# A change to a kernel

A Trainium2 kernel in raw Bass. Each change is traced through the code before it is run; then its result is given, and at the end why.

## The inputs

From the reference program:

~~~python
kernel_name = 'mk_macaron_d1_jaxref_r8_ff24c4'
~~~

The reference program's inputs, by name, type and shape:

~~~text
L0_attn_hidden_states: float32 [1, 2048, 256]
L0_attn_in_proj_w: float32 [256, 1344]
L0_attn_conv_w: float32 [768, 4]
L0_attn_conv_b: float32 [768]
L0_attn_A_log: float32 [64]
L0_attn_D: float32 [64]
L0_attn_dt_bias: float32 [64]
L0_attn_norm_w: float32 [512]
L0_attn_out_proj_w: float32 [512, 256]
L0_ffn_lut: float32 [16]
L0_ffn_gate_idx: int32 [688, 256]
L0_ffn_up_idx: int32 [688, 256]
L0_ffn_down_idx: int32 [256, 688]
~~~

## The kernel

This version passes the check below. Parts that the changes do not touch are left out, as marked.

~~~python
import math
from contextlib import ExitStack
import concourse.bass as bass
from concourse import mybir
F32 = mybir.dt.float32
F32R = mybir.dt.float32r
BF16 = mybir.dt.bfloat16
I32 = mybir.dt.int32
ALU = mybir.AluOpType
ACT = mybir.ActivationFunctionType
P = 128
L = 2048
HID = 256
KC = HID // P
TILES = L // P
GT = 4
GROUPS = TILES // GT
GN = GT * P
FF = 688
FCH = 6
FLAST = FF - 5 * P
LUT = 16
INTER = 512
HEADS = 64
PD = INTER // HEADS
NS = 128
KCONV = 4
CONV = INTER + 2 * NS
PROJ = 2 * INTER + 2 * NS + HEADS
PCH = 11
XCH = CONV // P
Q = 32
NB = P // Q
PARTS = 3
# ... lines 35 to 38 left out
HG = 16
# ... lines 40 to 45 left out
def split_mm(pe, out, w_hi, w_lo, x_hi, x_lo, start, stop):
    pe.matmul(out, w_hi, x_hi, start=start, stop=False)
    pe.matmul(out, w_hi, x_lo, start=False, stop=False)
    return pe.matmul(out, w_lo, x_hi, start=False, stop=stop)
def build_masks(pool, T, built):
    m_seg, m_end, m_row, tri, below = T["m_seg"], T["m_end"], T["m_row"], T["tri"], T["below"]
    pool.memset(m_end[:, :, :], 1.0).then_inc(built, 1)
    pool.memset(m_row[:, :, :, :], 1.0).then_inc(built, 1)
    pool.memset(tri[:, :], 1.0).then_inc(built, 1)
    pool.wait_ge(built, 3)
    n = 3
    for b in range(NB):
        r = slice(Q * b, Q * b + Q)
        pool.affine_select(out=tri[r, :], in_=tri[r, :], compare_op=ALU.is_ge, fill=0.0, base=0, pattern=[[1, Q]],
                           channel_multiplier=-1).then_inc(built, 1)
        pool.wait_ge(built, n + 1)
        n += 1
    K = PARTS * Q
    pool.tensor_scalar(below[:, :], tri[:, :], -1.0, 1.0, ALU.mult, ALU.add).then_inc(built, 1)
    pool.wait_ge(built, n + 1)
    pool.tensor_tensor(m_seg[:, :, :], tri[0:K, :].unsqueeze(2).broadcast_to([K, Q, Q]),
                       below[0:K, :].unsqueeze(1).broadcast_to([K, Q, Q]), ALU.mult).then_inc(built, 1)
    n += 2
    ends = m_end[:, 0:NB, :]
    pool.affine_select(out=ends, in_=ends, compare_op=ALU.is_gt, fill=0.0, base=0, pattern=[[0, NB], [-1, P]],
                       channel_multiplier=1).then_inc(built, 1)
    pool.wait_ge(built, n + 1)
    pool.affine_select(out=ends, in_=ends, compare_op=ALU.is_gt, fill=0.0, base=Q, pattern=[[Q, NB], [0, P]],
                       channel_multiplier=-1).then_inc(built, 1)
    pool.wait_ge(built, n + 2)
    rows = m_row[:, :, :, :]
    pool.affine_select(out=rows, in_=rows, compare_op=ALU.is_ge, fill=0.0, base=0, pattern=[[0, 2], [Q, NB], [1, Q]],
                       channel_multiplier=-1).then_inc(built, 1)
    pool.wait_ge(built, n + 3)
    block_rows = m_row[:, 0, :, :]
    pool.affine_select(out=block_rows, in_=block_rows, compare_op=ALU.is_ge, fill=0.0, base=0,
                       pattern=[[-Q, NB], [0, Q]], channel_multiplier=1).then_inc(built, 1)
# ... lines 83 to 89 left out
def build_front(nc, T, A, norm):
    with ExitStack() as ctx:
        sb = lambda n, s, d=F32: ctx.enter_context(nc.sbuf_tensor(n, s, d))
        ps = lambda n, s: ctx.enter_context(nc.psum_tensor(n, s, F32))
        sem = lambda n: ctx.enter_context(nc.semaphore(n))
# ... lines 95 to 112 left out
        bank = ((gate[0][:, :], gate[1][:, :], up[0][:, :]), (up[1][:, :], flat(down[0]), flat(down[1])))
        vec_in, x0_in, x_in, win_in, wout_in, *gu_in = map(sem, (
            "vec_in", "x0_in", "x_in", "win_in", "wout_in", "gu_in0", "gu_in1", "gu_in2", "gu_in3"))
        dn_in, ident_ok, half_ok, entry_ok, zeroed, hz, two_ok, lut_ok, table_ok = map(sem, (
            "dn_in", "ident_ok", "half_ok", "entry_ok", "zeroed", "hz", "two_ok", "lut_ok", "table_ok"))
        mask_ok, amask_ok, used_ok, aused_ok, evac_ok, split_hi, wout_s = map(sem, (
            "mask_ok", "amask_ok", "used_ok", "aused_ok", "evac_ok", "split_hi", "wout_s"))
        gate_ok, up_ok, silu_ok, h_ok, h_hi, h_lo, down_ok, res_ok, stored = map(sem, (
            "gate_ok", "up_ok", "silu_ok", "h_ok", "h_hi", "h_lo", "down_ok", "res_ok", "stored"))
        win, wout, wgu, wd, x_res = T["win"], T["wout"], T["wgu"], T["wd"], T["x_res"]
# ... lines 123 to 135 left out
        def _(sp):
# ... lines 137 to 139 left out
            sp.dma_start(T["x_res"][:, 0:GT, :], x_in_dram[:, 0:GT, :]).then_inc(x0_in, 16)
# ... lines 141 to 143 left out
            sp.dma_start(T["x_res"][:, GT:, :], x_in_dram[:, GT:, :]).then_inc(x_in, 16)
# ... lines 145 to 196 left out
        def _(dve):
# ... lines 198 to 240 left out
            for g in range(GROUPS):
# ... lines 242 to 266 left out
                for j in range(GT // 2):
                    dve.wait_ge(down_ok, g * (GT // 2) + j + 1)
                    xt = x_res[:, g * GT + 2 * j:g * GT + 2 * j + 2, :].rearrange("p t c -> p (t c)")
                    dve.scalar_tensor_tensor(xt, flat(down[j]), 0.5, xt, ALU.mult, ALU.add).then_inc(res_ok, 1)
        @block.scalar
        def _(act):
# ... lines 273 to 287 left out
            def evac(unit):
                act.wait_ge(aused_ok, unit + 1)
                for hl in range(2):
                    half = slice(H64 * hl, H64 * hl + H64)
                    if unit < QTR:
                        r = slice(H64 * (unit % 2), H64 * (unit % 2) + H64)
                        for b, cols in columns(unit):
                            ins = act.activation(wgu[r, hl, unit // 2, :, :].rearrange("p c n -> p (c n)")[:, cols],
                                                 b[half, 0:cols.stop - cols.start], ACT.Copy)
                    else:
                        d = unit - QTR
                        for e in range(2 if d < FCH - 1 else 2 - hl):
                            at = HID * e if d < FCH - 1 else 0
                            ins = act.activation(wd[H64 * e:H64 * e + H64, hl, d, :], down_bank(d)[half, at:at + HID], ACT.Copy)
                ins.then_inc(evac_ok, 1)
# ... lines 303 to 318 left out
            for g in range(GROUPS):
                for c in range(FCH):
                    r = rows(c)
                    act.wait_ge(gate_ok, g * FCH + c + 1)
                    act.activation(sg[c % 2][0:r, :], gate[c % 2][0:r, :], ACT.Silu).then_inc(silu_ok, 1)
# ... lines 324 to 326 left out
                    act.activation(hT[0:r, 0, c, :], h[0:r, :], ACT.Copy).then_inc(h_hi, 1)
# ... lines 328 to 337 left out
                    if g == 2 and c == 4:
                        act.wait_ge(wout_s, 4)
                        act.activation(wout[:, 0, :, :], wout_raw[:, :, :], ACT.Copy).then_inc(split_hi, 1)
                norm.act_hi(act, g + 1)
        @block.tensor
        def _(pe):
            x_hi, x_lo = norm.xT[:, 0], norm.xT[:, 1]
            def lookup(unit, first=0, last=PAIRS):
# ... lines 346 to 356 left out
                for p in (*range(1, PAIRS), 0)[first:last]:
# ... lines 358 to 364 left out
                    for b, cols in columns(unit):
                        ins = pe.matmul(b[:, 0:cols.stop - cols.start], table[:, p, :, :].rearrange("p a c -> p (a c)"),
                                        mask[:, cols], start=p == 1, stop=p == 0)
                    ins.then_inc(used_ok if p else aused_ok, 1)
# ... lines 369 to 375 left out
            for g in range(GROUPS):
                for c in range(FCH):
# ... lines 378 to 382 left out
                    for dst, wc, done in parts:
                        for kc in range(KC):
                            if wc == 0:
                                norm.pe_ready(pe, g, kc)
                            last = split_mm(pe, dst[:, :], wgu[:, 0, kc, wc, :], wgu[:, 1, kc, wc, :],
                                            x_hi[:, kc, norm.tokens(g)], x_lo[:, kc, norm.tokens(g)],
                                            kc == 0, kc == KC - 1)
                            if kc == KC - 1:
                                last.then_inc(done, 1)
# ... lines 392 to 403 left out
                for n, (j, t, chunks) in enumerate(parts):
                    if n < GT // 2 and g:
                        pe.wait_ge(res_ok, (g - 1) * (GT // 2) + j + 1)
                    tok = slice(P * (2 * j + t), P * (2 * j + t) + P)
                    for c in chunks:
                        if n == 0 or n == 2:
                            pe.wait_ge(h_lo, g * FCH + c + 1)
                        last = down_mm(pe, down[j][:, t, :], hT, wd, c, tok)
                    if t:
                        last.then_inc(down_ok, 1)
class Norm:
    def __init__(self, nc, ctx, T, tag, side="left", sems=None, banks=True):
        sb = lambda n, s, d=F32: ctx.enter_context(nc.sbuf_tensor(tag + n, s, d, side=side))
        sem = lambda n: (sems or ctx).enter_context(nc.semaphore(tag + n))
        self.T = T
# ... lines 419 to 425 left out
        self.pt = [ctx.enter_context(nc.psum_tensor(f"{tag}pt{k}", [P, GN], F32)) for k in range(KC)] if banks else None
        self.stat_ok, self.mv_ok, self.ve_ok, self.rstd_ok = map(sem, ("stat_ok", "mv_ok", "ve_ok", "rstd_ok"))
        self.xn_ok, self.pt_ok, self.hi_ok, self.lo_ok = map(sem, ("xn_ok", "pt_ok", "hi_ok", "lo_ok"))
        self.stat_seen = sem("stat_seen")
# ... lines 430 to 436 left out
    def dve_stats(self, dve, g):
        for t in range(GT):
            dve.bn_stats(self.stats[:, t, :], self.rows(g, t)).then_inc(self.stat_ok, 1)
        dve.wait_ge(self.stat_ok, (g + self.base) * GT + GT)
# ... lines 441 to 443 left out
        dve.wait_ge(self.mv_ok, (g + self.base) * GT + GT)
# ... lines 445 to 456 left out
    def pe_transpose(self, pe, g):
        pe.wait_ge(self.xn_ok, (g + self.base) * GT + GT)
        pe.wait_ge(self.lo_ok, (g + self.base) * KC + KC)
        for kc in range(KC):
            for t in range(GT):
                last = pe.transpose(self.pt[kc][:, P * t:P * t + P], self.xn[:, t, P * kc:P * kc + P],
                                    self.T["ident"][:, :])
        last.then_inc(self.pt_ok, 1)
    def act_hi(self, act, g):
        act.wait_ge(self.pt_ok, g + self.base + 2)
        for kc in range(KC):
            act.activation(self.xT[:, 0, kc, self.tokens(g)], self.pt[kc][:, :], ACT.Copy).then_inc(self.hi_ok, 1)
    def dve_lo(self, dve, g):
        for kc in range(KC):
            dve.wait_ge(self.hi_ok, (g + self.base) * KC + kc + 1)
# ... lines 472 to 475 left out
def build_in_proj(nc, T, norm):
    with ExitStack() as ctx:
        sb = lambda n, s, d=F32: ctx.enter_context(nc.sbuf_tensor(n, s, d))
        sem = lambda n: ctx.enter_context(nc.semaphore(n))
        norm.base = GROUPS
        HALO = KCONV - 1
        H = GN // 2
        HT = H // P
# ... lines 484 to 490 stand in the diff
        cw, cb = T["conv_w"], T["conv_b"]
        u, ln = (dl[:, n, :, :, :].rearrange("p b t h -> p (b t h)") for n in range(2))
        rest, rest_t = ln, ln.rearrange("p (t h) -> p t h", h=HEADS)
        raw = T["w"][:, 0:2, :].rearrange("p a t -> p (a t)")
        e = T["w"][:, 2:4, :].rearrange("p a t -> p (a t)")
# ... lines 496 to 502 stand in the diff
        def quarter(src, q):
            bank_q = src[q // 2][:, q % 2 * HT * P:q % 2 * HT * P + HT * P].rearrange("p (t c) -> p t c", t=HT)
            return bank_q.rearrange("p t (k h) -> p k t h", k=2)
# ... lines 506 to 517 stand in the diff
        @block.vector
        def _(dve):
            dve.tensor_scalar(cw[:, :, :], cw[:, :, :], MUP_X, None, ALU.mult).then_inc(w_ok, 1)
            dve.memset(pre[:, :, 0:HALO], 0.0).then_inc(carry_ok, XCH)
# ... lines 522 to 524 left out
            for g in range(GROUPS):
# ... lines 526 to 528 left out
                for n, x in enumerate(CONVS):
                    if not ahead and n == 0:
                        dve.wait_ge(eA_ok, 1)
                        dve.tensor_scalar(A_col[:, :], A_col[:, :], -1.0, None, ALU.mult).then_inc(A_ok, 1)
# ... lines 533 to 542 left out
                    if not ahead and n == 3:
                        dve.wait_ge(hi_ok, GROUPS)
                        for q in range(GROUPS):
                            dve.tensor_tensor(by_token(rest_t, q), quarter(norm.pt, q), by_token(ab[:, 0, :, :], q),
                                              ALU.subtract).then_inc(rest_ok, 1)
                    if not ahead and n == 4:
                        dve.wait_ge(hi_ok, GROUPS + 1)
                        dve.wait_ge(rest_ok, GROUPS)
                        dve.tensor_tensor(rest[:, :], rest[:, :], part(1), ALU.subtract).then_inc(rest_ok, 1)
                    dve.wait_ge(ev_ok, AT[g, 4 + x] + 1)
# ... lines 553 to 562 left out
        def _(pool):
            norm.pool_rstd(pool, LAST)
            for g in range(LAST):
                if g == 0:
                    pool.memset(T["xbd"][:, :, :, :], 0.0).then_inc(T["blank"], 1)
                for n, x in enumerate(CONVS):
                    pool.wait_ge(tap_ok, (g * XCH + n + 1) * HALO)
                    pool.tensor_copy(pre[:, x, 0:HALO], pre[:, x, GN:GN + HALO]).then_inc(carry_ok, 1)
            pool.wait_ge(tr_dt, 2)
            pool.memset(T["w"][:, :, :], 0.0).then_inc(T["blank"], 1)
        @block.scalar
        def _(act):
            act.wait_ge(w_ok, 1)
            def silu(g, n):
                act.wait_ge(tap_ok, (g * XCH + n + 1) * HALO)
                dst = conv_out(g, CONVS[n])
                act.activation(dst, dst, ACT.Silu).then_inc(silu_ok, 1)
            def evac(g, c):
                n = AT[g, c]
                act.wait_ge(mm_ok, n + 1)
                src = bank[n % 4][:, :]
                if c < 4:
                    act.activation(zs[:, g, c, :], src, ACT.Silu, scale=MUP_Z).then_inc(ev_ok, 1)
                elif c < 4 + XCH:
                    x = c - 4
                    act.wait_ge(carry_ok, g * XCH + CONVS.index(x) + 1 if g else XCH)
                    act.activation(pre[:, x, HALO:HALO + GN], src, ACT.Copy)
                    act.activation(conv_out(g, x), src.rearrange("p (t c) -> p t c", c=P), ACT.Identity,
                                   scale=cw[:, x, HALO:HALO + 1], bias=cb[:, x:x + 1]).then_inc(ev_ok, 1)
                else:
                    for k, r in halves:
                        act.activation(raw[r, H * g:H * g + H], src[r, H * k:H * k + H], ACT.Identity,
                                       bias=T["dt_b"][r, 0:1]).then_inc(raw_ok, 1)
                    act.wait_ge(raw_ok, 2 * g + 2)
# ... lines 597 to 646 stand in the diff
                sp.wait_ge(hi_ok, part + GROUPS)
                for b in range(NB):
                    sp.dma_start(T["abk"][Q * part:Q * part + Q, b, :, :], ab[Q * b:Q * b + Q, part, :, :]
                                 ).then_inc(T["abk_in"], 16)
        @block.tensor
        def _(pe):
            x_hi, x_lo = norm.xT[:, 0], norm.xT[:, 1]
            for n, (g, c) in enumerate(ORDER):
                if n >= 4:
                    pe.wait_ge(ev_ok, n - 3)
                for kc in range(KC):
                    if (g, c) in ((g, CONV_C[0]), (LAST, DT)):
                        norm.pe_ready(pe, g, kc)
                    ins = split_mm(pe, bank[n % 4][:, :], win[:, 0, kc, c, :], win[:, 1, kc, c, :],
                                   x_hi[:, kc, norm.tokens(g)], x_lo[:, kc, norm.tokens(g)], kc == 0, kc == KC - 1)
# ... lines 662 to 668 stand in the diff
                                           T["ident"][:, :])
                    ins.then_inc(tr_dt, 1)
                    pe.wait_ge(by_head, 1)
                    pe.wait_ge(norm.lo_ok, 2 * GROUPS * KC + KC)
                    for t in range(GROUPS * HT):
# ... lines 674 to 679 stand in the diff
        ps = lambda n, s: ctx.enter_context(nc.psum_tensor(n, s, F32))
        sem = lambda n: ctx.enter_context(nc.semaphore(n))
# ... lines 682 to 690 stand in the diff
        bg = [sb(f"bg_{b}", [P, 2 * P + Q]) for b in range(2)]
        gs = [sb(f"gs_{b}", [P, Q]) for b in range(2)]
        tmp, y, yf, sq, u = (sb(n, [P, INTER]) for n in ("tmp", "y", "yf", "sq", "u"))
        ssum = sb("ssum", [P, 2, P])
        ve, eps, rstd = sb("ve_y", [P, 1]), sb("eps", [P, 1]), sb("rstd_y", [P, 1])
        uh = sb("uh", [P, 2, 4, P], F32R)
        seg = [ps(f"seg{b}", [P, IU, HEADS]) for b in range(2)]
        XB, BG, new, prior = ps("XB", [P, INTER]), ps("BG", [P, GN]), ps("new", [P, INTER]), ps("prior", [P, INTER])
        intra, yo = ps("intra", [P, NB, HG, PD]), ps("yo", [P, INTER])
# ... lines 700 to 706 stand in the diff
            "gate_ok", "up_ok", "silu_ok", "h_ok", "h_hi", "h_lo", "down_ok", "sum_ok"))
        hT, h, sg, wgu, wd = T["f2_hT"], T["f2_h"], (T["f2_sg0"], T["f2_sg1"]), T["wgu"], T["wd"]
        norm.pt = [t[:, :, :].rearrange("p a c -> p (a c)") for t in seg]
        gate, up = (BG[:, :], XB[:, :]), (new[:, :], prior[:, :])
        down = (intra[:, :, :, :].rearrange("p b h d -> p (b h d)"), yo[:, :])
        LAST = TILES - 1
# ... lines 713 to 719 stand in the diff
                eng.wait_ge(s[name], value)
        def steps():
            for c in range(TILES + 2):
                yield c, c - 1, c - 2, c < TILES, 0 <= c - 1 < TILES, c >= 2
        def heads(ap):
            return ap.rearrange("p (h d) -> p h d", d=PD)
# ... lines 726 to 728 left out
        def _(sp):
            sp.wait_ge(s["yf_ok"], 4 * 12)
            sp.wait_ge(s["from_ok"], 12)
            for name in ("wgu", "wd"):
                chip = T[name][tuple([slice(None)] * len(T[name].shape))].bitcast(F32)
# ... lines 734 to 736 left out
            for g in range(GROUPS):
                sp.wait_ge(sum_ok, (g + 1) * (GT // 2))
                sp.dma_start(dst[:, g * GT:g * GT + GT, :], x_res[:, g * GT:g * GT + GT, :]).then_inc(stored, 16)
            sp.wait_ge(stored, 16 * GROUPS)
        @block.tensor
        def _(pe):
            def segments(a, n):
# ... lines 744 to 748 left out
                if n == 0:
                    for i in range(NB + 1):
                        for part in range(PARTS):
                            ins = pe.matmul(out[:, i, :], T["m_end"][:, i, :], ab[:, part, a, :], start=part == 0,
                                            stop=part == PARTS - 1)
                else:
                    for i in range(IU):
                        for b in range(NB):
                            ins = pe.matmul(out[Q * b:Q * b + Q, i, :], T["m_seg"][:, IU * (n - 1) + i, :],
# ... lines 758 to 763 stand in the diff
                elif c:
                    wait(pe, "t2_ok", TILES)
                    wait(pe, "y1_ok", TILES)
                else:
                    pe.wait_ge(loaded, 32)
                    wait(pe, "bgs_ok", TILES)
                    wait(pe, "state_ok", TILES)
                parts = [(gate[c % 2], c, gate_ok), (up[c % 2], 5 + c, up_ok)] if c < FCH - 1 \
                    else [(gate[c % 2], GUC - 1, gate_ok)]
                for bank, wc, done in parts:
                    for kc in range(KC):
                        if wc == 0:
                            norm.pe_ready(pe, g, kc)
                        last = split_mm(pe, bank, wgu[:, 0, kc, wc, :], wgu[:, 1, kc, wc, :],
                                        x_hi[:, kc, norm.tokens(g)], x_lo[:, kc, norm.tokens(g)], kc == 0, kc == KC - 1)
                    last.then_inc(done, 1)
            def product(g):
# ... lines 781 to 783 left out
                if g == 0:
                    pe.wait_ge(hz, 1)
                    wait(pe, "y_ok", TILES)
                    wait(pe, "res_ok", TILES)
                for n, (j, t, chunks) in enumerate(parts):
                    if n < GT // 2 and g:
                        pe.wait_ge(sum_ok, (g - 1) * (GT // 2) + j + 1)
                    tok = slice(P * (2 * j + t), P * (2 * j + t) + P)
                    for c in chunks:
                        if n == 0 or n == 2:
                            pe.wait_ge(h_lo, g * FCH + c + 1)
                        last = down_mm(pe, down[j][:, HID * t:HID * t + HID], hT, wd, c, tok)
# ... lines 796 to 806 stand in the diff
                    wait(pe, "bgs_ok", a)
                    pe.transpose(BG[:, 0:P], cv[:, a, 4, :], T["ident"][:, :])
                    pe.matmul(BG[:, P:2 * P], cv[:, a, 4, :], cv[:, a, 5, :], start=True, stop=True)
                    for b in range(NB):
                        r = slice(Q * b, Q * b + Q)
                        ins = pe.matmul(BG[r, 2 * P:2 * P + Q], cv[:, a, 4, r], cv[:, a, 5, r], start=True, stop=True)
                    ins.then_inc(s["bg_ok"], 1)
                    segments(a, 0)
                if do_z:
                    if z == LAST:
                        hidden(0, 1)
                    wait(pe, "y_ok", z + 1)
                    wait(pe, "res_ok", z)
                    for b in range(NB):
                        ins = pe.transpose(yo[:, P * b:P * b + P], y[:, P * b:P * b + P], T["ident"][:, :])
                    ins.then_inc(s["ytr_ok"], 1)
                    if z == LAST:
# ... lines 824 to 841 stand in the diff
                    wait(pe, "state_ok", b_ + 1)
                    for b in range(NB):
                        for g in range(4):
                            ins = pe.matmul(XB[Q * g:Q * g + Q, P * b:P * b + P], cv[:, b_, 5, Q * b:Q * b + Q],
                                            state[b_ % 2][:, P * g:P * g + P], start=True, stop=True)
                    ins.then_inc(s["from_ok"], 1)
                    wait(pe, "w_ok", NB * (b_ + 1) if b_ < LAST else NB * LAST + NB - 1)
                    wait(pe, "y1_ok", b_)
                    for b in range(1, NB):
                        for g in range(4):
                            ins = pe.matmul(prior[Q * g:Q * g + Q, P * b:P * b + P],
                                            bg[b_ % 2][:, P + Q * b:P + Q * b + Q], w[:, b - 1, P * g:P * g + P],
                                            start=True, stop=True)
                    ins.then_inc(s["prior_ok"], 1)
                    if b_ < LAST:
                        pe.matmul(new[:, :], bg[b_ % 2][:, 0:P], w[:, NB - 1, :], start=True, stop=True
                                  ).then_inc(s["new_ok"], 1)
                    else:
                        wait(pe, "m_ok", (UNITS - 1) * TILES)
# ... lines 861 to 888 stand in the diff
                for c in range(0 if g else 4, FCH):
                    hidden(g, c)
                if g < GROUPS - 1:
                    norm.pe_transpose(pe, g + 1)
                product(g)
        @block.scalar
        def _(act):
            def decays(a, n):
# ... lines 897 to 900 left out
                else:
                    wait(act, "w_ok", NB * (a - 1))
                    wait(act, "tmp_ok", a - 1)
                    act.activation(ends[a % 2][:, :].rearrange("p (n h) -> p n h", h=HEADS), seg[u_ % 2][:, 0:NB + 1, :],
                                   ACT.Exp).then_inc(s["exp_ok"], 1)
            def silu(g, c):
                act.wait_ge(gate_ok, g * FCH + c + 1)
                act.activation(sg[c % 2][0:rows(c), :], gate[c % 2][0:rows(c), :], ACT.Silu).then_inc(silu_ok, 1)
# ... lines 909 to 923 stand in the diff
                    wait(act, "new_ok", a - 1)
                    act.activation(bg[a % 2][:, :], BG[:, 0:2 * P + Q], ACT.Copy).then_inc(s["bgs_ok"], 1)
                    decays(a, 0)
                    decays(a, 1)
# ... lines 928 to 934 stand in the diff
                    silu(0, 1)
                if do_z:
                    wait(act, "yf_ok", 4 * (z + 1))
                    wait(act, "red_ok", z)
                    act.activation(sq[:, :], yf[:, :], ACT.Square).then_inc(s["sq_ok"], 1)
                    wait(act, "u_ok", z + 1)
                    wait(act, "out_ok", z)
                    act.activation(uh[:, 0, :, :], u[:, :].rearrange("p (g t) -> p g t", g=4), ACT.Copy
# ... lines 943 to 950 stand in the diff
                    for c in range(2, 4):
                        silu(0, c)
                        high(0, c)
                if do_a:
                    decays(a, 3)
                if do_z:
                    wait(act, "out_ok", z + 1)
                    wait(act, "rs_ok", z)
                    act.activation(ve[:, :], yo[:, HID:HID + 1], ACT.Identity, scale=1.0 / INTER,
                                   bias=eps[:, 0:1]).then_inc(s["ve_ok"], 1)
                if do_a:
                    decays(a, 4)
                if b_ == LAST:
                    silu(0, 0)
                    high(0, 0)
            for g in range(GROUPS):
                for c in range(0 if g else 4, FCH):
                    silu(g, c)
# ... lines 969 to 972 left out
        def _(dve):
# ... lines 974 to 994 left out
            for a, b_, z, do_a, do_b, do_z in steps():
                if do_a:
                    wait(dve, "x_ok", a + 1)
                    wait(dve, "xbd_ok", NB * (a - 1))
                    wait(dve, "w_ok", NB * (a - 1))
                    dve.tensor_tensor(heads(xdt[a % 2][:, :]), heads(XB[:, :]),
                                      T["dt_tok"][:, a, :].unsqueeze(2).broadcast_to([P, HEADS, PD]), ALU.mult
                                      ).then_inc(s["xdt_ok"], 1)
                if do_z:
# ... lines 1004 to 1006 left out
                    for g in range(4):
# ... lines 1008 to 1011 left out
                        ).then_inc(s["yf_ok"], 1)
                    wait(dve, "yf_ok", 4 * (z + 1))
                    wait(dve, "uhi_ok", z)
                    wait(dve, "ulo_ok", z)
                    dve.tensor_tensor(u[:, :].rearrange("p (g t) -> p g t", g=4),
                                      yf[:, :].rearrange("p (g t) -> p g t", g=4),
                                      zs[:, z // GT, :, z % GT * P:z % GT * P + P], ALU.mult).then_inc(s["u_ok"], 1)
                    wait(dve, "sq_ok", z + 1)
                    wait(dve, "out_ok", z)
# ... lines 1021 to 1023 left out
                    dve.tensor_tensor(ssum[:, 0, :], ssum[:, 0, :], ssum[:, 1, :], ALU.add).then_inc(s["red_ok"], 1)
# ... lines 1025 to 1035 left out
                if do_a:
                    wait(dve, "gs_ok", a + 1)
                    wait(dve, "intra_ok", a - 1)
                    masked(a, 1)
                    masked(a, 2)
                if do_b:
                    wait(dve, "dl_ok", 4)
# ... lines 1043 to 1052 left out
                if do_b:
                    wait(dve, "t1_ok", b_ + 1)
                    dve.tensor_tensor(y[:, P:], prior[:, P:], y[:, P:], ALU.add).then_inc(s["y1_ok"], 1)
                if do_b and b_ < LAST:
# ... lines 1057 to 1059 left out
                    dve.tensor_tensor(state[(b_ + 1) % 2][:, :], new[:, :], tmp[:, :], ALU.add).then_inc(s["state_ok"], 1)
                if do_a:
                    masked(a, 3)
                if do_z:
                    wait(dve, "out_ok", z + 1)
                    wait(dve, "rs_ok", z + 1)
                    dve.scalar_tensor_tensor(x_res[:, z, :], yo[:, 0:HID], rstd[:, 0:1], x_res[:, z, :], ALU.mult,
                                             ALU.add).then_inc(s["res_ok"], 1)
                if do_b:
                    wait(dve, "intra_ok", b_ + 1)
# ... lines 1070 to 1083 left out
            for g in range(GROUPS):
# ... lines 1085 to 1094 left out
                for j in range(GT // 2):
                    dve.wait_ge(down_ok, g * (GT // 2) + j + 1)
                    xt = x_res[:, g * GT + 2 * j:g * GT + 2 * j + 2, :].rearrange("p t c -> p (t c)")
                    dve.scalar_tensor_tensor(xt, down[j], 0.5, xt, ALU.mult, ALU.add).then_inc(sum_ok, 1)
        @block.gpsimd
        def _(pool):
            def weighted(a, n):
                wait(pool, "exp_ok", a * UNITS + 1)
                wait(pool, "xdt_ok", a + 1)
                wait(pool, "prior_ok" if n < NB - 1 else "new_ok", a)
                r = slice(0, Q * (n + 1))
                pool.tensor_tensor(heads(w[r, n, :]), heads(xdt[a % 2][r, :]),
# ... lines 1107 to 1113 stand in the diff
                    wait(pool, "bgs_ok", a + 1)
                    wait(pool, "m_ok", (UNITS - 1) * (a - 1))
                    pool.tensor_tensor(gs[a % 2][:, :], bg[a % 2][:, 2 * P:], T["tri"][:, :], ALU.mult
                                       ).then_inc(s["gs_ok"], 1)
                if do_b and b_ < LAST:
                    wait(pool, "exp_ok", b_ * UNITS + 1)
                    wait(pool, "state_ok", b_ + 1)
                    pool.tensor_tensor(heads(tmp[:, :]), heads(state[b_ % 2][:, :]),
                                       ends[b_ % 2][:, NB * HEADS:].unsqueeze(2).broadcast_to([P, HEADS, PD]), ALU.mult
                                       ).then_inc(s["tmp_ok"], 1)
                if do_z:
                    wait(pool, "uhi_ok", z + 1)
                    wait(pool, "out_ok", z)
                    pool.tensor_tensor(uh[:, 1, :, :].rearrange("p g t -> p (g t)"), u[:, :],
                                       uh[:, 0, :, :].bitcast(F32).rearrange("p g t -> p (g t)"), ALU.subtract
                                       ).then_inc(s["ulo_ok"], 1)
                if do_a:
# ... lines 1131 to 1134 left out
                if do_z:
                    wait(pool, "ve_ok", z + 1)
                    wait(pool, "res_ok", z)
# ... lines 1138 to 1144 left out
                if b_ == LAST:
                    wait(pool, "seg_ok", UNITS * TILES)
                    wait(pool, "xdt_ok", TILES)
# ... lines 1148 to 1150 left out
def build(nc, A, out):
    T = {}
    for name, shape, dt in (("wgu_dram", (P, 2, KC, GUC, P), F32), ("wd_dram", (P, 2, FCH, HID), F32)):
        T[name] = nc.dram_tensor(name, shape, dt, kind="Internal").ap()
    with ExitStack() as base:
# ... lines 1156 to 1158 left out
        put(base, ("x_res", [P, TILES, HID]), ("wout", [P, 2, 4, HID], F32R), ("ident", [P, P]), ("ones", [P, 1]),
            ("m_half", [P, GT]), ("m_seg", [PARTS * Q, Q, Q], BF16), ("m_end", [P, NB + 1, P], BF16),
            ("m_row", [P, 2, NB, Q], BF16), ("tri", [P, Q]), ("below", [P, Q]), ("vec", [P, sum(n for _, n in VEC)]))
        T["built"] = base.enter_context(nc.semaphore("built"))
# ... lines 1163 to 1166 left out
        ffn_w = (("wgu", [P, 2, KC, GUC, P], F32R), ("wd", [P, 2, FCH, HID], F32R))
        mamba_t = (("cv", [P, TILES, XCH, P]), ("zs", [P, GROUPS, 4, GN]), ("dl", [P, 2, NB, TILES, HG]),
                   ("xbd", [P, HEADS, NB, PD]), ("w", [P, NB, INTER]), ("dt_tok", [P, TILES, HEADS]),
                   ("ab", [P, PARTS, TILES, HEADS], BF16), ("abk", [PARTS * Q, NB, TILES, HEADS], BF16))
        with ExitStack() as plan:
# ... lines 1172 to 1175 left out
            put(plan, ("f2_h", [P, GN]))
            put(plan, ("plan_zs", [P, words(*[t[1] for t in mamba_t[1:5]]) - NORM_WORDS - GN]))
            put(plan, ("f2_hT", [P, 2, FCH, GN], F32R), ("f2_sg0", [P, GN]), ("f2_sg1", [P, GN]))
        with ExitStack() as win_s:
            norm = Norm(nc, win_s, T, "n1_", side="right")
            put(win_s, ("win", [P, 2, KC, PCH, P], F32R), side="right")
            with ExitStack() as ffn1:
                put(ffn1, *ffn_w)
                build_front(nc, T, A, norm)
            mamba = ExitStack()
            put(mamba, *mamba_t)
            T["abk_in"], T["blank"] = (mamba.enter_context(nc.semaphore(n)) for n in ("abk_in", "blank"))
            build_in_proj(nc, T, norm)
        build_scan(nc, T, norm2, out)
        mamba.close()
def _laid_out(inputs):
    import numpy as np
    get = lambda name: np.asarray(inputs[name])
    gate, up, down = (get(f"L0_ffn_{n}_idx") for n in ("gate", "up", "down"))
    cut = 5 * P
    gu = np.full((HID, GUC * P), LUT, gate.dtype)
    gu[:, 0:cut], gu[:, cut:2 * cut] = gate.T[:, 0:cut], up.T[:, 0:cut]
    gu[:, 2 * cut:2 * cut + FLAST], gu[:, 2 * cut + H64:2 * cut + H64 + FLAST] = gate.T[:, cut:], up.T[:, cut:]
    dn = np.full((HALVES * H64, HID), LUT, down.dtype)
# ... lines 1200 to 1203 left out
    rows = {"lut_pair": np.concatenate([np.tile(lut[0:PAIRS], (H64, 1)),
# ... lines 1205 to 1208 left out
            "d_ch": np.repeat(get("L0_attn_D").reshape(4, HG).T, PD, axis=0)}
    return dict(x=get("L0_attn_hidden_states"), in_w=np.concatenate([w, w[:, PROJ - HEADS:]], axis=1),
                out_w=get("L0_attn_out_proj_w"), gu=gu.reshape(QTR, H64, GUC * P).swapaxes(0, 1),
                dn=dn.reshape(HALVES, H64, HID).swapaxes(0, 1), vec=np.concatenate([rows[n] for n, _ in VEC], axis=1))
# ... lines 1213 to 1225 left out
~~~

## The check

Each version is built for the chip and then run in the instruction-level simulator with its race detector on. The run must end, and the outputs must be finite and agree with the reference within bounds. A version can fail by a data race, a semaphore race, a deadlock, NaN or inf, wrong values, a read of memory that it has not written, or a refusal by the build. The simulator fills memory that was never written with NaN and refuses most reads of bytes that still belong to an earlier tile. The race detector takes semaphore waits and drains, with what follows from them, as order. Queue order serves between TensorE's matmuls and transposes, except in the row-tile case below; on another engine it does not order a compute instruction's write after an earlier compute instruction's read, whatever the distance. It also counts as data races, when nothing orders them, two engines on one PSUM bank and 32-partition quadrant, reads included; two matmuls from different row tiles of one tiling mode into one bank and quadrant; and two Pool instructions in which different Q7 cores both read or both write the same 16 partitions, the cores being counted from each operand's start partition. A wait on an engine's compute instruction covers its earlier compute instructions. Most reads of SBUF or PSUM bytes last written under another tensor's name are refused, padding included.

## Change 1, to the kernel above

~~~diff
--- before.py
+++ after.py
@@ -484,7 +484,7 @@
         ALL = GROUPS * H
         LAST = GROUPS - 1
         pre = sb("pre", [P, XCH, HALO + GN])
-        A_col, spare = sb("A_col", [P, 1]), sb("spare", [P, 1])
+        A_col = sb("A_col", [P, 1])
         bank = [ctx.enter_context(nc.psum_tensor(f"pj{b}", [P, GN], F32)) for b in range(4)]
         pt_dt = [ctx.enter_context(nc.psum_tensor(f"pt_dt{k}", [P, GN], F32)) for k in range(2)]
         win, cv, zs, dt_tok, ab, dl = (T[n] for n in ("win", "cv", "zs", "dt_tok", "ab", "dl"))
@@ -496,7 +496,9 @@
         mm_ok, ev_ok, carry_ok, tap_ok, silu_ok, w_ok = map(sem, ("mm_ok", "ev_ok", "carry_ok", "tap_ok", "silu_ok", "w_ok"))
         raw_ok, abs_ok, exp_ok, eA_ok, A_ok, u_ok, nd_ok, ln_ok, s_ok, dt_ok = map(sem, (
             "raw_ok", "abs_ok", "exp_ok", "eA_ok", "A_ok", "u_ok", "nd_ok", "ln_ok", "s_ok", "dt_ok"))
-        tr_dt, dttok_ok, by_head, hi_ok, rest_ok = map(sem, ("tr_dt", "dttok_ok", "by_head", "part_ok", "rest_ok"))
+        tr_dt, dttok_ok, by_head, hi_ok, rest_ok, row_ok = map(sem, (
+            "tr_dt", "dttok_ok", "by_head", "part_ok", "rest_ok", "row_ok"))
+        MASKS = 3 + NB + 2 + 4
         part = lambda n: ab[:, n, :, :].rearrange("p t h -> p (t h)")
         by_token = lambda t, q: t[:, q * GT:q * GT + GT, :].rearrange("p (k t) h -> p k t h", k=2)
         halves = [(k, slice(HEADS * k, HEADS * k + HEADS)) for k in range(2)]
@@ -506,12 +508,11 @@
         CONVS = (4, 5, 0, 1, 2, 3)
         DT = 10
         CONV_C = tuple(4 + x for x in CONVS)
-        ORDER = [(g, c) for g in range(LAST) for c in (CONV_C[0], DT, *CONV_C[1:], *((DT + 1,) if g == LAST - 1 else ()),
-                                                        0, 1, 2, 3)]
-        ORDER = [(LAST, DT) if c > DT else (g, c) for g, c in ORDER]
-        ORDER += [(LAST, c) for c in (*CONV_C[0:4], 0, CONV_C[4], 1, CONV_C[5], 2, 3)]
+        ORDER = [(g, c) for g in range(LAST) for c in (*CONV_C[0:2], DT, *CONV_C[2:], *((0, 1, 2, 3) if g < LAST - 1 else ()))]
+        ORDER += [(LAST, DT), *((LAST, c) for c in CONV_C[0:3]), (LAST - 1, 0), (LAST - 1, 1), (LAST, CONV_C[3]),
+                  (LAST - 1, 2), (LAST - 1, 3), (LAST, CONV_C[4]), (LAST, CONV_C[5]), *((LAST, c) for c in range(4))]
         AT = {chunk: n for n, chunk in enumerate(ORDER)}
-        TRANSPOSE_BEHIND = CONV_C[3]
+        TRANSPOSE_BEHIND = CONV_C[1]
         block = ctx.enter_context(nc.Block())
         def conv_out(g, x):
             return cv[:, g * GT:g * GT + GT, x, :]
@@ -597,50 +598,50 @@
                     act.sem_inc(ev_ok, 1)
             for g, c in ORDER:
                 evac(g, c)
-                if c == DT and 0 < g < LAST:
+                if g < LAST - 1:
+                    if c == DT and g:
+                        silu(g - 1, XCH - 1)
+                    if c < 4:
+                        silu(g, c + 1)
+                if g == LAST - 1 and c == DT:
                     silu(g - 1, XCH - 1)
-                if g < LAST and c == CONV_C[4]:
+                if g < LAST and c == CONV_C[2]:
                     norm.act_hi(act, g + 1)
                 if g < LAST and c == CONV_C[5]:
                     silu(g, 0)
-                if g < LAST and c < 4 and (g, c) != (LAST - 1, 3):
-                    silu(g, c + 1)
                 if (g, c) == (LAST, DT):
                     act.activation(e, raw, ACT.Abs).then_inc(abs_ok, 1)
-                if (g, c) == (LAST - 1, 3):
-                    act.activation(spare[:, :], T["ones"][:, :], ACT.Ln).then_inc(abs_ok, 1)
-                    act.wait_ge(abs_ok, 2)
+                    act.wait_ge(abs_ok, 1)
                     act.activation(e, e, ACT.Exp, scale=-1.0).then_inc(exp_ok, 1)
                     act.activation(A_col[:, :], T["a_col"], ACT.Exp).then_inc(eA_ok, 1)
-                if g < LAST:
-                    continue
-                if c == CONV_C[1]:
+                if (g, c) == (LAST, CONV_C[2]):
                     act.wait_ge(u_ok, 1)
                     act.activation(ln[:, :], u[:, :], ACT.Ln).then_inc(ln_ok, 1)
-                    silu(LAST - 1, 4)
-                    silu(LAST - 1, 5)
-                if c == CONV_C[2]:
+                    silu(LAST - 1, 1)
+                if (g, c) == (LAST - 1, 0):
+                    silu(LAST - 1, 2)
+                if (g, c) == (LAST - 1, 1):
                     act.wait_ge(A_ok, 1)
                     act.wait_ge(dt_ok, 1)
                     act.activation(e, raw, ACT.Copy, scale=A_col[:, 0:1]).then_inc(by_head, 1)
-                if c == 0:
+                if (g, c) == (LAST, CONV_C[3]):
+                    silu(LAST - 1, 3)
+                if (g, c) == (LAST - 1, 2):
                     act.wait_ge(tr_dt, 2)
                     for q in range(GROUPS):
                         act.activation(by_token(ab[:, 0, :, :], q), quarter(norm.pt, q), ACT.Copy).then_inc(hi_ok, 1)
-                if c == 1:
-                    silu(LAST, 0)
+                    silu(LAST - 1, 4)
+                if (g, c) == (LAST, CONV_C[4]):
                     act.wait_ge(rest_ok, GROUPS)
                     act.activation(part(1), rest[:, :], ACT.Copy).then_inc(hi_ok, 1)
-                if c == 2:
-                    silu(LAST, 1)
-                    silu(LAST, 2)
+                if (g, c) == (LAST, CONV_C[5]):
+                    silu(LAST - 1, 5)
                     act.wait_ge(rest_ok, GROUPS + 1)
                     act.activation(part(2), rest[:, :], ACT.Copy).then_inc(hi_ok, 1)
-                if c == 3:
                     for q in range(GROUPS):
                         act.activation(by_token(dt_tok, q), quarter(pt_dt, q), ACT.Copy).then_inc(dttok_ok, 1)
-            for n in range(3, XCH):
-                silu(LAST, n)
+                if g == LAST and 1 <= c < 4:
+                    silu(LAST, c - 1)
         @block.sync
         def _(sp):
             for part in range(PARTS):
@@ -662,7 +663,7 @@
                 ins.then_inc(mm_ok, 1)
                 if g < LAST and c == TRANSPOSE_BEHIND:
                     norm.pe_transpose(pe, g + 1)
-                if g == LAST and c == 0:
+                if (g, c) == (LAST - 1, 1):
                     pe.wait_ge(dt_ok, 1)
                     for t in range(GROUPS * HT):
                         ins = pe.transpose(pt_dt[t // GT][:, t % GT * P:t % GT * P + P], raw[:, P * t:P * t + P],
@@ -674,6 +675,20 @@
                         ins = pe.transpose(norm.pt[t // GT][:, t % GT * P:t % GT * P + P], e[:, P * t:P * t + P],
                                            T["ident"][:, :])
                     ins.then_inc(tr_dt, 1)
+            pe.wait_ge(T["built"], MASKS)
+            pe.wait_ge(hi_ok, GROUPS + 2)
+            pe.wait_ge(dttok_ok, GROUPS)
+            for n in (2, 3, 0, 1):
+                if n < 2:
+                    pe.wait_ge(ev_ok, len(ORDER))
+                for half in range(2):
+                    for g in range(4):
+                        for part in range(PARTS):
+                            ins = pe.matmul((*bank[2:], *pt_dt)[n][Q * g:Q * g + Q, 256 * half:256 * half + 256],
+                                            T["m_row"][:, n // 2, n % 2 * 2 + half, :],
+                                            ab[:, part, :, HG * g:HG * g + HG], start=part == 0, stop=part == PARTS - 1)
+            ins.then_inc(row_ok, 1)
+            pe.wait_ge(row_ok, 1)
 def build_scan(nc, T, norm, out):
     with ExitStack() as ctx:
         sb = lambda n, s, d=F32: ctx.enter_context(nc.sbuf_tensor(n, s, d))
@@ -682,9 +697,11 @@
         UNITS = 5
         IU = Q // (UNITS - 1)
         EW = (NB + 1) * HEADS
-        room = sb("room", [P, 2 * FCH * GN + 2 * GN - TILES * HEADS - PARTS * TILES * HEADS // 2 - NB * TILES * HEADS // 2])
+        xbd = (sb("xbd_even", [P, HEADS, NB, PD]), T["xbd"])
+        room = sb("room", [P, 2 * FCH * GN + 2 * GN - TILES * HEADS - PARTS * TILES * HEADS // 2
+                           - NB * TILES * HEADS // 2 - HEADS * NB * PD])
         mmat = [sb(f"mmat_{b}", [P, Q, HEADS]) for b in range(2)]
-        xbd, w = T["xbd"], T["w"]
+        w = T["w"]
         ends = [sb(f"ends_{b}", [P, EW]) for b in range(2)]
         xdt = [sb(f"xdt_{b}", [P, INTER]) for b in range(2)]
         state = [sb(f"state_{b}", [P, INTER]) for b in range(2)]
@@ -700,7 +717,7 @@
         names = ("set_ok", "x_ok", "bg_ok", "seg_ok", "exp_ok", "m_ok", "bgs_ok", "gs_ok", "xdt_ok", "w_ok", "tmp_ok",
                  "state_ok", "from_ok", "prior_ok", "new_ok", "intra_ok", "t2_ok", "t1_ok", "y1_ok", "y_ok", "ytr_ok",
                  "yf_ok", "sq_ok", "u_ok", "uhi_ok", "ulo_ok", "half_ok", "red_ok", "out_ok", "ve_ok", "rs_ok",
-                 "res_ok", "xbd_ok", "row_ok", "dl_ok")
+                 "res_ok", "xbd_ok", "late_ok", "dl_ok")
         s = {n: sem("c_" + n) for n in names}
         loaded, stored, hz = sem("ffn_loaded"), sem("stored"), sem("f2_hz")
         gate_ok, up_ok, silu_ok, h_ok, h_hi, h_lo, down_ok, sum_ok = (sem("f2_" + n) for n in (
@@ -713,7 +730,6 @@
         cv, zs, x_res, wout, ab, dl = (T[n] for n in ("cv", "zs", "x_res", "wout", "ab", "dl"))
         row_bank = [t.rearrange("p (b t) -> p b t", b=2) for t in (
             new[:, :], prior[:, :], intra[:, :, :, :].rearrange("p b h d -> p (b h d)"), yo[:, :])]
-        MASKS = 3 + NB + 2 + 4
         block = ctx.enter_context(nc.Block())
         def wait(eng, name, value):
             if value > 0:
@@ -758,6 +774,13 @@
                                             T["abk"][:, b, a, :], start=True, stop=True)
                 ins.then_inc(s["seg_ok"], 1)
             x_hi, x_lo = norm.xT[:, 0], norm.xT[:, 1]
+            def block_products(b_, first, last):
+                for hh in range(first, last):
+                    for g in range(4):
+                        h = HG * g + hh
+                        ins = pe.matmul(intra[Q * g:Q * g + Q, :, hh, :], mmat[b_ % 2][:, :, h], xbd[b_ % 2][:, h, :, :],
+                                        start=True, stop=True)
+                return ins
             def hidden(g, c):
                 if g or c >= 2:
                     pe.wait_ge(h_ok, g * FCH + c - 1)
@@ -796,11 +819,11 @@
                     if t:
                         last.then_inc(down_ok, 1)
             pe.wait_ge(T["blank"], 2)
-            pe.wait_ge(T["built"], MASKS)
-            pe.wait_ge(T["abk_in"], 16 * PARTS * NB)
             for a, b_, z, do_a, do_b, do_z in steps():
                 if do_a:
                     wait(pe, "t2_ok", a - 1)
+                    if a == TILES - GT:
+                        wait(pe, "late_ok", 3)
                     for g in range(4):
                         ins = pe.transpose(XB[:, P * g:P * g + P], cv[:, a, g, :], T["ident"][:, :])
                     ins.then_inc(s["x_ok"], 1)
@@ -824,18 +847,10 @@
                         hidden(0, 2)
                         hidden(0, 3)
                 if do_a:
+                    if a == 0:
+                        pe.wait_ge(T["abk_in"], 16 * PARTS * NB)
                     segments(a, 1)
                     segments(a, 2)
-                if a == 0:
-                    for n in range(4):
-                        for half in range(2):
-                            for g in range(4):
-                                for part in range(PARTS):
-                                    ins = pe.matmul(row_bank[n][Q * g:Q * g + Q, half, :],
-                                                    T["m_row"][:, n // 2, n % 2 * 2 + half, :],
-                                                    ab[:, part, :, HG * g:HG * g + HG], start=part == 0,
-                                                    stop=part == PARTS - 1)
-                        ins.then_inc(s["row_ok"], 1)
                 if do_b:
                     wait(pe, "dl_ok", 4)
                     wait(pe, "xdt_ok", min(a, TILES - 1) + 1)
@@ -861,28 +876,27 @@
                         norm.pe_transpose(pe, 0)
                 if do_a:
                     segments(a, 3)
-                if do_z:
-                    wait(pe, "yf_ok", 4 * (z + 1))
-                    wait(pe, "red_ok", z + 1)
-                    pe.matmul(yo[:, HID:HID + 1], ssum[:, 0, :], T["ones"][:, 0:1], start=True, stop=True)
-                    wait(pe, "uhi_ok", z + 1)
-                    wait(pe, "ulo_ok", z + 1)
-                    for k in range(4):
-                        ins = split_mm(pe, yo[:, 0:HID], uh[:, 0, k, :], uh[:, 1, k, :], wout[:, 0, k, :],
-                                       wout[:, 1, k, :], k == 0, k == 3)
-                    ins.then_inc(s["out_ok"], 1)
-                if b_ == LAST:
-                    hidden(0, 0)
                 if do_b:
                     wait(pe, "m_ok", (UNITS - 1) * (b_ + 1))
                     wait(pe, "xbd_ok", NB * (b_ + 1))
                     wait(pe, "y_ok", b_)
-                    for hh in range(HG):
-                        for g in range(4):
-                            h = HG * g + hh
-                            ins = pe.matmul(intra[Q * g:Q * g + Q, :, hh, :], mmat[b_ % 2][:, :, h], xbd[:, h, :, :],
-                                            start=True, stop=True)
-                    ins.then_inc(s["intra_ok"], 1)
+                    block_products(b_, 0, HG // 2)
+                if do_z:
+                    wait(pe, "yf_ok", 4 * (z + 1))
+                    wait(pe, "uhi_ok", z + 1)
+                    for k in range(4):
+                        for hl in range(2):
+                            pe.matmul(yo[:, 0:HID], uh[:, 0, k, :], wout[:, hl, k, :], start=k + hl == 0, stop=False)
+                    wait(pe, "ulo_ok", z + 1)
+                    for k in range(4):
+                        pe.matmul(yo[:, 0:HID], uh[:, 1, k, :], wout[:, 0, k, :], start=False, stop=k == 3)
+                    wait(pe, "red_ok", z + 1)
+                    pe.matmul(yo[:, HID:HID + 1], ssum[:, 0, :], T["ones"][:, 0:1], start=True, stop=True
+                              ).then_inc(s["out_ok"], 1)
+                if b_ == LAST:
+                    hidden(0, 0)
+                if do_b:
+                    block_products(b_, HG // 2, HG).then_inc(s["intra_ok"], 1)
                 if do_a:
                     segments(a, 4)
             for g in range(GROUPS):
@@ -909,15 +923,12 @@
             def high(g, c):
                 act.wait_ge(h_ok, g * FCH + c + 1)
                 act.activation(hT[0:rows(c), 0, c, :], h[0:rows(c), :], ACT.Copy).then_inc(h_hi, 1)
-            def blocks_of_x(b_, first, last):
-                wait(act, "xdt_ok", b_ + 1)
-                wait(act, "intra_ok", b_)
-                for b in range(first, last):
-                    r = slice(Q * b, Q * b + Q)
-                    act.activation(xbd[r, :, b, :], heads(xdt[b_ % 2][r, :]), ACT.Copy).then_inc(s["xbd_ok"], 1)
+            act.wait_ge(T["blank"], 2)
+            wait(act, "set_ok", 2)
+            for x in range(1, 4):
+                last = cv[:, TILES - GT:, x, :]
+                act.activation(last, last, ACT.Silu).then_inc(s["late_ok"], 1)
             for a, b_, z, do_a, do_b, do_z in steps():
-                if do_b:
-                    blocks_of_x(b_, 0, 1)
                 if do_a:
                     wait(act, "bg_ok", a + 1)
                     wait(act, "gs_ok", a - 1)
@@ -928,7 +939,6 @@
                     decays(a, 2)
                 if a == 0:
                     for n in range(4):
-                        wait(act, "row_ok", n + 1)
                         act.activation(dl[:, n // 2, n % 2 * 2:n % 2 * 2 + 2, :, :].rearrange("p b t h -> p b (t h)"),
                                        row_bank[n], ACT.Exp).then_inc(s["dl_ok"], 1)
                 if z == LAST:
@@ -943,8 +953,12 @@
                                    ).then_inc(s["uhi_ok"], 1)
                 if b_ == LAST:
                     norm.act_hi(act, 0)
-                if do_b:
-                    blocks_of_x(b_, 1, NB)
+                if do_a:
+                    wait(act, "xdt_ok", a + 1)
+                    wait(act, "intra_ok", a - 1)
+                    for b in range(NB):
+                        r = slice(Q * b, Q * b + Q)
+                        act.activation(xbd[a % 2][r, :, b, :], heads(xdt[a % 2][r, :]), ACT.Copy).then_inc(s["xbd_ok"], 1)
                 if z == LAST:
                     act.wait_ge(hz, 1)
                     high(0, 1)
@@ -1107,7 +1121,8 @@
                                    ends[a % 2][r, n * HEADS:(n + 1) * HEADS].unsqueeze(2)
                                    .broadcast_to([Q * (n + 1), HEADS, PD]), ALU.mult).then_inc(s["w_ok"], 1)
             pool.memset(eps[:, :], EPS).then_inc(s["set_ok"], 1)
-            pool.wait_ge(s["set_ok"], 1)
+            pool.memset(xbd[0][:, :, :, :], 0.0).then_inc(s["set_ok"], 1)
+            pool.wait_ge(s["set_ok"], 2)
             pool.wait_ge(T["blank"], 2)
             for a, b_, z, do_a, do_b, do_z in steps():
                 if do_a:
~~~

### Trace

1. The hunks, in order.
- `spare` goes.
- `row_ok` becomes an in_proj semaphore and `MASKS` moves there.
- `ORDER` and `TRANSPOSE_BEHIND` change, and the ACT hooks are rearranged. The group 3 silus n = 3..5 leave in_proj.
- PE's raw transposes now follow (2,1).
- A new tail of in_proj's PE stream writes the row products into `(*bank[2:], *pt_dt)`.
- In the scan, `xbd` becomes a pair with the new `xbd_even`, and `room` shrinks by 2048 words.
- `late_ok` replaces the scan's `row_ok`. The waits on `built` and `abk_in` are removed or moved, and the scan's row matmuls go.
- The `intra` work is split around the `yo` work, and `yo`'s matmuls are reordered.
- `late_ok` silus are added. The xbd copies move to `do_a`, the `row_ok` wait before the `dl` Exp goes, and Pool gets a memset of `xbd[0]`.

2. Is `ORDER` complete? `CONV_C` is (8,9,4,5,6,7). Groups 0 and 1 give 11 chunks each and group 2 gives 7. The tail gives 1+3+2+1+2+2+4 = 15. That makes 44 = 4·11, each pair once. Group 3's first chunk is (3,10), and `(LAST, DT)` is in the `pe_ready` test. The transpose follows (g,9), while `act_hi` follows the evacuation of (g,4), which PE issues later. The bank wait `ev_ok >= n-3` keeps its form.

3. Can the softplus chain deadlock?
- (3,10) gives `exp_ok` and `eA_ok`, so DVE gives `A_ok` at n = 0.
- `Ln` follows the evacuation of (3,4), and `by_head` follows (2,1) once `dt_ok` has come.
- PE's transposes follow the matmuls of (2,1), which ACT can evacuate on its own. `tr_dt` reaches 2 and ACT at (2,2) gives `hi_ok` 4.
- DVE at n = 3 waits for 4, then gives `rest_ok` 4. ACT at (3,6) gives 5. DVE at n = 4 gives `rest_ok` 5, and ACT at (3,7) gives 6.
- No cycle appears in the printed lines. The DVE lines that produce `u_ok` and `dt_ok` are left out.

4. Is every silu still done? Groups 0 and 1 do n = 0 at c = 7, n = 1..4 at c = 0..3, and n = 5 at the next DT. Group 2 does n = 0 at c = 7, 1 at (3,4), 2 at (2,0), 3 at (3,5), 4 at (2,2), and 5 at (3,7). Group 3 does 0, 1, 2 at c = 1, 2, 3. That leaves `CONVS[3:6]` = x 1, 2, 3, exactly `for x in range(1, 4)` over tiles 12..15. PE waits `late_ok` 3 at a = 12 before transposing those. Whether the last taps are ordered before these reads depends on the block's exit and on left-out lines, so no finding rests there.

5. Are the row matmuls ordered inside in_proj? They wait `built`, then `hi_ok` 6, which covers `part(2)`, and `dttok_ok` 4, which covers the last reads of `pt_dt`. For n = 0, 1 they wait `ev_ok` 44, so pj2 and pj3 have been evacuated. Each output is 32 partitions by 256 columns. Each half's group starts with `start=True` after the other half has finished, and the Trainium skill's PSUM page says `first_mm` clears bits, not data, so the first half survives. `row_ok` is waited on at the end.

6. Where do these products lie? In in_proj the live PSUM tensors are the two `norm.pt` banks, `pj0..pj3`, `pt_dt0` and `pt_dt1`, eight banks in all. In the scan the order is seg0, seg1, XB, BG, new, prior, intra, yo. By position pj2 is new, pj3 is prior, pt_dt0 is intra and pt_dt1 is yo. The physical bytes therefore agree with `row_bank`.

7. Who writes `new`, `prior`, `intra`, `yo` under those names before they are read? The reader is `act.activation(dl[...], row_bank[n], ACT.Exp)` at a == 0, with
`row_bank = [... new[:, :], prior[:, :], intra..., yo[:, :]]`.
The removed hunk held the only writes to them in the scan before that read. At step 0 PE writes XB, BG and seg: `do_b` and `do_z` are false, so `new`, `prior`, `intra` and `yo` stay untouched. The last writes to those bytes carry the names pj2, pj3, pt_dt0 and pt_dt1. The check refuses most reads of bytes last written under another tensor's name. Nothing in the new code re-declares or shares the tensor: `bank` and `pt_dt` are opened on in_proj's ExitStack and the scan opens its own. At n = 0 the very first Exp reads `new`, on every schedule.

8. Does another line give `row_bank` the old handles? The diff leaves `row_bank` as context, unchanged, built from the scan's tensors. Values that must cross the boundary in SBUF, `cv`, `zs`, `ab`, `xbd`, are carried through `T` under one name; these four banks are not. The finding stands.

9. Is `xbd_even` sound? Pool writes it with a memset under that name, and ACT waits `set_ok` 2 before its diagonal copies. Copy a waits `intra_ok` a-1, which covers tile a-2, the last user of that parity. `xdt` reuse is held by DVE's `xbd_ok` NB*(a-1). For size, 7168-1024-1536-2048-2048 = 512 words are left for `room`. `sg0` overlaps `xbd_even` at words 6144..6656, but `silu(0,0)` needs `gate_ok` from `hidden(0,0)`, which PE issues in step 16, after the products of tile 14 in step 15.

10. Do the split `intra` and `yo` work? The wait `y_ok` b_ precedes both halves, and every output has its own columns with start and stop set. In `yo`, columns 0..255 finish before `start=True` on column 256, so no accumulation is open. `out_ok` now sits on the last matmul. `ulo_ok` is waited before `uh[:, 1]`, and `uhi_ok` before `uh[:, 0]`. `abk_in` is waited before `segments(0, 1)`, the first reader of `abk`.

11. Weighing: the reordering, the late silus and the double `xbd` raise no certain fault in the printed code. The cross-block PSUM hand-over is met at scan step 0 on every schedule. The values would be right in the banks, but the read goes through names that never wrote them. The forecast is a refused read of another tensor's data.

Verdict before the run: it reads memory that it has not written, or goes out of bounds (chance of passing: 15 in 100).

### Result

The version read memory that it had not written, or went out of bounds.

~~~text
RuntimeError: Attempt to read data for psum tensor new (id: 19) accessed memory that's potentially conflicting with
  - pj2 (line 488, 
~~~

## Trying a fix

Step 7 found this fault. The first Exp of the scan reads `new` (id: 19) through `row_bank[0]`, while those bytes were last written as `pj2`, opened at line 488; the message is cut after that name. `prior`, `intra` and `yo` would follow. The repair reads the products under their in_proj names.

~~~diff
--- before.py
+++ after.py
@@ -643,4 +643,10 @@
                 if g == LAST and 1 <= c < 4:
                     silu(LAST, c - 1)
+            act.wait_ge(tap_ok, GROUPS * XCH * HALO)
+            act.wait_ge(row_ok, 1)
+            for n in range(4):
+                act.activation(dl[:, n // 2, n % 2 * 2:n % 2 * 2 + 2, :, :].rearrange("p b t h -> p b (t h)"),
+                               (*bank[2:], *pt_dt)[n][:, :].rearrange("p (b t) -> p b t", b=2), ACT.Exp).then_inc(row_ok, 1)
+            act.wait_ge(row_ok, 5)
         @block.sync
         def _(sp):
@@ -729,6 +735,4 @@
         LAST = TILES - 1
         cv, zs, x_res, wout, ab, dl = (T[n] for n in ("cv", "zs", "x_res", "wout", "ab", "dl"))
-        row_bank = [t.rearrange("p (b t) -> p b t", b=2) for t in (
-            new[:, :], prior[:, :], intra[:, :, :, :].rearrange("p b h d -> p (b h d)"), yo[:, :])]
         block = ctx.enter_context(nc.Block())
         def wait(eng, name, value):
@@ -940,6 +944,5 @@
                 if a == 0:
                     for n in range(4):
-                        act.activation(dl[:, n // 2, n % 2 * 2:n % 2 * 2 + 2, :, :].rearrange("p b t h -> p b (t h)"),
-                                       row_bank[n], ACT.Exp).then_inc(s["dl_ok"], 1)
+                        act.sem_inc(s["dl_ok"], 1)
                 if z == LAST:
                     silu(0, 1)
~~~

All four Exps now read the names that PE wrote, after `row_ok` 1. They overwrite `u` and `ln` in `dl`, whose known readers are covered by `dt_ok`, `rest_ok` 5 and `hi_ok` 6. ACT waits for `row_ok` 5, so its four `dl_ok` increments in the scan follow the writes. The wait for 72 taps also covers the late silus. Left-out readers, or a fault hidden later in the scan, remain the risk. Chance of passing: 77 in 100.

The patched version passed the check.

The passing run bears the cause out, and the patch cures the fault; no chip run was made. "The first Exp of the scan" is inexact: `decays(0, 0)` issues an earlier one on `seg`. That `dt_ok` covers the readers of `u` is inferred over left-out lines. The `tap_ok` wait was not tested alone. The overlap of the row `Exp` work with scan step 0 is given up.

## Why change 1 failed

The rule is the check's own: "Most reads of SBUF or PSUM bytes last written under another tensor's name are refused", and the Exp's read of `new` is one of them. Agreement of bank, position and value does not help, and neither does order between the engines.

In the kernel before the change, the scan's own matmuls wrote `row_bank[n]` under the names read, and ACT waited for each bank.

On a chip the names do not exist. By the printed allocation order the right values lie in the banks read, and PE waits on `row_ok` first, so likely only the checker objects; not run.

The trace in hindsight. Step 7 decided it, and step 6's bank order is borne out by the message for `new` and `pj2`; the other three pairs follow by the same count and were not reached. Recounted: `ORDER` 22 + 7 + 15 = 44; `room` 7168 - 1024 - 1536 - 2048 - 2048 = 512 words; tile 14's products at step 15, `hidden(0, 0)` at step 16.

Step 3 left open the producers of `u_ok` and `dt_ok`, and step 4 the last taps of group 3, both on left-out lines. The patched version keeps the order, the late silus and the `xbd` pair, and its run ended without a deadlock. It also waits for all 72 taps before the block ends, so its pass does not show whether the taps were ordered without that wait.

To carry over. When a change separates a write from its read, in SBUF or in PSUM, check that the bytes read were last written under the name of the tensor that is read; for most reads equal addresses do not satisfy the simulator.
